# A change to a kernel

A Trainium2 kernel in raw Bass. Each change is traced through the code before it is run; then its result is given, and at the end why.

## The inputs

From the reference program:

~~~python
kernel_name = 'mk_decoder_preln_d2_seqx_r4_87e854'
~~~

The reference program's inputs, by name, type and shape:

~~~text
x: float32 [16, 256, 256]
ctx_1024: float32 [16, 256, 256]
fside_BxSxS2_0: float32 [16, 256, 256]
mask_BxS2_if1: int32 [16, 256]
L0_attn_q: float32 [256]
L0_attn_k: float32 [256]
L0_attn_log_decay: float32 [16]
L0_attn_norm_weight: float32 [256]
L0_attn_o_w: float32 [256, 256]
L0_xattn_Wq: float32 [256, 256]
L0_xattn_bq: float32 [256]
L0_xattn_Wk: float32 [256, 256]
L0_xattn_bk: float32 [256]
L0_xattn_Wv: float32 [256, 256]
L0_xattn_bv: float32 [256]
L0_xattn_Wo: float32 [256, 256]
L0_xattn_bo: float32 [256]
L0_ffn_gate_w: float32 [8, 256]
L0_ffn_w1: float32 [8, 256, 1024]
L0_ffn_b1: float32 [8, 1024]
L0_ffn_w2: float32 [8, 1024, 256]
L0_ffn_b2: float32 [8, 256]
L1_attn_ln1_g: float32 [256]
L1_attn_ln1_b: float32 [256]
L1_attn_ln2_g: float32 [256]
L1_attn_ln2_b: float32 [256]
L1_attn_time_decay: float32 [256]
L1_attn_time_first: float32 [256]
L1_attn_time_mix_k: float32 [256]
L1_attn_time_mix_v: float32 [256]
L1_attn_time_mix_r: float32 [256]
L1_attn_att_Wk: float32 [256, 256]
L1_attn_att_Wv: float32 [256, 256]
L1_attn_att_Wr: float32 [256, 256]
L1_attn_att_Wo: float32 [256, 256]
L1_attn_cm_k: float32 [256]
L1_attn_cm_r: float32 [256]
L1_attn_ffn_Wk: float32 [1024, 256]
L1_attn_ffn_Wr: float32 [256, 256]
L1_attn_ffn_Wv: float32 [256, 1024]
L1_xattn_Wq: float32 [256, 256]
L1_xattn_bq: float32 [256]
L1_xattn_Wk: float32 [256, 256]
L1_xattn_bk: float32 [256]
L1_xattn_Wv: float32 [256, 256]
L1_xattn_bv: float32 [256]
L1_xattn_Wo: float32 [256, 256]
L1_xattn_bo: float32 [256]
L1_xattn_lambda_bias: float32 []
L1_ffn_weight: float32 [256, 256]
L1_ffn_bias: float32 [256]
~~~

## The kernel

This version passes the check below. Parts that the changes do not touch are left out, as marked.

~~~python
from contextlib import ExitStack
import concourse.bass as bass
from concourse import mybir
F32 = mybir.dt.float32
BF16 = mybir.dt.bfloat16
F16 = mybir.dt.float16
FP8 = mybir.dt.float8e4
I32 = mybir.dt.int32
U32 = mybir.dt.uint32
ALU = mybir.AluOpType
ACT = mybir.ActivationFunctionType
AX = mybir.AxisListType
P = 128
B = 16
S = 256
D = 256
H = 16
DH = D // H
NT = B * S // P
TB = S // P
DC = D // P
E = 8
HID = 1024
HC = HID // P
LN_EPS = 1e-5
HEAD = 1
class Chain:
    def __init__(self, eng, sem):
        self.eng, self.sem, self.n = eng, sem, 0
    def done(self, ins):
        self.n += 1
        return ins.then_inc(self.sem, 1)
    def wait(self):
        self.eng.wait_ge(self.sem, self.n)
    def close(self):
        self.wait()
        self.eng.sem_clear(self.sem)
        self.n = 0
def wait_alone(eng, stood, *waits):
    for sem, n in waits:
        eng.wait_ge(sem, n + HEAD)
    eng.sem_inc(stood, 1)
def make_identity(pool, ident, sem, dtype_one=1.0):
    pool.memset(ident, 0.0).then_inc(sem, 1)
    pool.wait_ge(sem, 1 + HEAD)
    pool.affine_select(out=ident, in_=ident, compare_op=ALU.not_equal, fill=1.0, base=0,
                       pattern=[[-1, P]], channel_multiplier=1).then_inc(sem, 1)
# ... lines 48 to 52 left out
        for j, block in enumerate(blocks[g:g + 4]):
            last = pe.transpose(banks[n % len(banks)][:, j * P:(j + 1) * P], block, ident)
        last.then_inc(turned, 1)
def evacuate_blocks(act, dests, banks, turned, freed):
    for n, dest in enumerate(dests):
        act.wait_ge(turned, n + 1 + HEAD)
        act.activation(dest, banks[n % len(banks)][:, 0:dest.shape[-1]], ACT.Copy).then_inc(freed, 1)
# ... lines 60 to 64 left out
        last = dve.bn_aggr(aggr[:, t, :], stats[:, t, :])
    last.then_inc(measured, 1)
def inverse_root(pool, out, in_, scale, add, minus_half, summed, ready, turn, stood):
    pool.tensor_scalar(out, in_, scale, add, ALU.mult, ALU.add).then_inc(summed, 1)
    wait_alone(pool, stood, (summed, turn + 1))
    pool.tensor_tensor(out, out, minus_half, ALU.pow).then_inc(ready, 1)
def layer_norm_apply(dve, src, out, aggr, rstd, normed):
    for t in range(TB):
        last = dve.tensor_scalar(out(t), src(t), aggr[:, t, 0:1], rstd[:, t:t + 1], ALU.subtract, ALU.mult)
    last.then_inc(normed, 1)
# ... lines 75 to 78 left out
def turns(eng, drain=False, ahead=1):
    after = 1 if ahead == 1 else 3
# ... lines 81 to 88 left out
def has_next(b, ahead=1):
    return not isinstance(b, int) or b + ahead < B
def tile_of(X, b, t):
    return X[:, bass.ds(b * TB + t, 1), :].rearrange("p a d -> p (a d)")
OWN = ("chain_", "stood_", "loaded", "ctx_in", "raw_in", "zeroed", "scattered", "stored")
class Phase:
    def __init__(self, nc, name):
        self.nc, self.name, self.ctx, self.sems = nc, name, ExitStack(), []
# ... lines 97 to 103 left out
    def sb(self, name, shape, dt=F32):
        return self.ctx.enter_context(self.nc.sbuf_tensor(f"{self.name}_{name}", shape, dt))
    def ps(self, name, shape=(P, 512), dt=F32):
        return self.ctx.enter_context(self.nc.psum_tensor(f"{self.name}_{name}", list(shape), dt))
    def sem(self, name):
        self.sems.append(self.nc.alloc_semaphore(f"{self.name}_{name}"))
        return self.sems[-1]
    def own(self, name):
        sem = self.sem(name)
        self.no_head.append(sem)
        return sem
    def block(self):
        self.nc.all_engine_barrier()
        for sem in self.sems:
# ... lines 118 to 121 left out
def flat(ap):
    return ap.rearrange("p a b -> p (a b)")
def columns(vec):
    return vec.rearrange("(c p) -> p c", p=P)
def decay_attention(nc, ins, X, x):
    with Phase(nc, "dec") as ph:
        ident = ph.sb("ident", [P, P])
        groups = ph.sb("groups", [P, P])
        ones = ph.sb("ones", [P, 1])
        w_nat = ph.sb("w_nat", [P, DC, D])
# ... lines 132 to 139 left out
        xn = ph.sb("xn", [P, 2, TB, D])
        stats = ph.sb("stats", [P, TB, 6])
        aggr = ph.sb("aggr", [P, TB, 2])
        rstd = ph.sb("rstd", [P, TB])
# ... lines 144 to 148 left out
        minus_half = ph.sb("minus_half", [P, TB])
# ... lines 150 to 154 left out
        ident_ready, groups_ready = ph.sem("ident_ready"), ph.sem("groups_ready")
        turned, freed = ph.sem("turned"), ph.sem("freed")
        qk_ready, coef_sum, consts = ph.sem("qk_ready"), ph.sem("coef_sum"), ph.sem("consts")
        wt_ready = ph.sem("wt_ready")
        normed, turned_x, v_ready = ph.sem("normed"), ph.sem("turned_x"), ph.sem("v_ready")
        scanned, squared, y_ready, added = ph.sem("scanned"), ph.sem("squared"), ph.sem("y_ready"), ph.sem("added")
        measured, rstd_ready = ph.sem("measured"), ph.sem("rstd_ready")
        var_eps, mean_eps = ph.sem("var_eps"), ph.sem("mean_eps")
        sum_sq_ready, rms_ready = ph.sem("sum_sq_ready"), ph.sem("rms_ready")
        stood_p = ph.own("stood_p")
        chain_v, chain_a = ph.own("chain_v"), ph.own("chain_a")
        block = ph.block()
# ... lines 167 to 289 left out
            def measure(n):
                layer_norm_stats(dve, chain, lambda t: tile_of(X, n, t), stats, aggr, measured)
            def norm(n, s):
                dve.wait_ge(rstd_ready, n + 1 + HEAD)
                layer_norm_apply(dve, lambda t: tile_of(X, n, t), lambda t: xn[:, s, t, :], aggr, rstd, normed)
# ... lines 295 to 325 left out
PAIRS = H // 2
UNITS = TB * PAIRS
RB = 8
OFF = 1e30
VW = 2 * DH
HG = P // VW
def cross_attention(nc, ins, X, layer, causal):
    low = causal
    DT = BF16 if low else F32
    name = f"L{layer}_xattn_"
    with Phase(nc, f"xa{layer}") as ph:
        ident = ph.sb("ident", [P, P], F32)
        ident_d = ph.sb("ident_d", [P, P], DT) if low else ident
        w_nat = ph.sb("w_nat", [P, 4, DC, D])
        w = ph.sb("w", [P, 4, DC, D], DT)
        cols = ph.sb("cols", [P, 2, DC])
        cols_d = ph.sb("cols_d", [P, 2, DC])
        rows = ph.sb("rows", [P, 2, D])
        rows_d = ph.sb("rows_d", [P, 2, D], DT) if low else rows
        side = ph.sb("side", [P, 2, 4])
        parity = ph.sb("parity", [P, 2])
        q_bias = ph.sb("q_bias", [P, DC, 2])
        lam_b = ph.sb("lam_b", [P, 1])
        minus_half = ph.sb("minus_half", [P, TB])
        stats = ph.sb("stats", [P, TB, 6])
        aggr = ph.sb("aggr", [P, TB, 2])
        rstd = ph.sb("rstd", [P, TB])
        ctx = ph.sb("ctx", [P, 2, TB, D])
        ctx_d = ph.sb("ctx_d", [P, TB, D], DT) if low else None
        xn = ph.sb("xn", [P, TB, D], DT)
        xT = ph.sb("xT", [P, DC, S], DT)
        cT = ph.sb("cT", [P, DC, S], DT)
        raw = ph.sb("raw", [P, 2, S], I32) if causal else ph.sb("raw", [P, 2, TB, S])
        key_off = ph.sb("key_off", [P, 2, S]) if causal else None
        neg = ph.sb("neg", [P, 2, TB, S])
# ... lines 361 to 368 left out
        sc = ph.sb("sc", [P, RB, 2, S])
        nmax = ph.sb("nmax", [P, RB, 2])
        pr = ph.sb("pr", [P, RB, 2, S])
        prT = ph.sb("prT", [P, RB, 2, TB, P])
        sums = ph.sb("sums", [P, H // HG, P])
        inv = ph.sb("inv", [P, TB, H])
        o = ph.sb("o", [P, TB, D], DT)
        oT = ph.sb("oT", [P, DC, S], DT)
        y_r = ph.sb("y_r", [P, TB, D], DT) if low else None
        y_f = ph.sb("y_f", [P, TB, D], DT if low else F32)
        p_a = ph.ps("p_a")
        p_ad = p_a[:, :].bitcast(BF16)[:, 0:512] if low else p_a
        p_s = [ph.ps(f"p_s{i}") for i in range(4)]
        p_p = [ph.ps(f"p_p{i}") for i in range(2)]
        p_o = ph.ps("p_o")
# ... lines 384 to 394 left out
        ctx_in = [ph.own(f"ctx_in{s}") for s in range(2)]
        raw_in = [ph.own(f"raw_in{s}") for s in range(2)]
        block = ph.block()
# ... lines 398 to 404 left out
        def at(b, n):
            return isinstance(b, int) and b == n
# ... lines 407 to 410 left out
        def has_next(b):
            return not isinstance(b, int) or b < B - 1
        @block.sync
        def _(sp):
            def load(b, h, s):
                sp.dma_start(ctx[:, s, :, :], ins["ctx_1024"][bass.ds(b, 1), :, :].rearrange("a (t p) d -> p (a t) d", p=P)).then_inc(ctx_in[s], 16)
                if causal:
                    sp.dma_start(raw[:, s, :], ins["mask_BxS2_if1"][bass.ds(b, 1), :].rearrange("a k -> (a k)").partition_broadcast(P)).then_inc(raw_in[s], 16)
                else:
                    sp.dma_start(raw[:, s, :, :], ins["fside_BxSxS2_0"][bass.ds(b, 1), :, :].rearrange("a (t p) k -> p (a t) k", p=P)).then_inc(raw_in[s], 16)
# ... lines 421 to 487 left out
            def add(b):
                wait_alone(pool, stood_p, (y_biased, b + 1))
                pool.tensor_tensor(X[:, bass.ds(TB * b, TB), :], y_f[:, :, :], X[:, bass.ds(TB * b, TB), :], ALU.add).then_inc(added, 1)
# ... lines 491 to 504 left out
        def head(n, e):
            (c, odd), i = divmod(n % PAIRS // 2, 2), 2 * (n % 2) + e
            return H // DC * c + 2 * i + odd
        def scored_in(n, e, t):
            return p_s[2 * (n % 2) + e][:, 0:keys(t)]
        def copied(m):
            return (p_copied_a, (m + 1) // 2) if m % 2 else (p_copied_v, m // 2 + 1)
        @block.tensor
        def _(pe):
            def turn(tiles, done):
                for c in range(DC):
                    for t in range(TB):
                        last = pe.transpose(p_ad[:, c * S + t * P:c * S + (t + 1) * P], tiles(t)[:, c * P:(c + 1) * P], ident_d[:, :])
                last.then_inc(done, 1)
            def project(n, src, done):
                for oc in range(DC):
                    for ic in range(DC):
                        last = pe.matmul(p_a[:, oc * S:(oc + 1) * S], w[:, n, ic, oc * P:(oc + 1) * P],
                                         src[:, ic, :], start=(ic == 0), stop=(ic == DC - 1))
                last.then_inc(done, 1)
            def project_rows(src, n, done):
                for t in range(TB):
                    for ic in range(DC):
                        last = pe.matmul(p_a[:, t * D:(t + 1) * D], src[:, ic, t * P:(t + 1) * P], w[:, n, ic, :],
                                         start=(ic == 0), stop=(ic == DC - 1))
                last.then_inc(done, 1)
# ... lines 531 to 536 left out
            def project_keys(b):
                pe.wait_ge(c_ready, b + 1 + HEAD)
                project(1, cT, k_proj)
            def turn_x(b):
                pe.wait_ge(normed, b + 1 + HEAD)
                pe.wait_ge(k_read, b + 1 + HEAD)
                turn(lambda t: xn[:, t, :], turned_x)
            def project_queries(b):
                pe.wait_ge(x_ready, b + 1 + HEAD)
                project(0, xT, q_proj)
            def project_values(b):
                pe.wait_ge(q_read, b + 1 + HEAD)
                project_rows(cT, 2, v_proj)
# ... lines 550 to 592 left out
            def turn_sums(done):
                pe.wait_ge(sums_read, done + HEAD)
                for g in range(H // HG):
                    last = pe.transpose(p_a[:, g * P:(g + 1) * P], sums[:, g, :], ident[:, :])
                last.then_inc(sums_turned, 1)
# ... lines 598 to 655 left out
        def turned_unit(m):
            nk = keys(m % UNITS // PAIRS) // P
            return prT[:, m % RB, :, 0:nk, :], p_p[m % 2][:, :].rearrange("p (e k q) -> p e k q", e=2, k=TB)[:, :, 0:nk, :]
        @block.scalar
        def _(act):
            def read_x(b):
                act.wait_ge(turned_x, b + 1 + HEAD)
                if not at(b, 0):
                    act.wait_ge(q_proj, b + HEAD)
                act.activation(flat(xT[:, :, :]), p_ad[:, :], ACT.Copy).then_inc(x_ready, 1)
# ... lines 666 to 670 left out
            def read_queries(b, s):
# ... lines 672 to 676 left out
                else:
                    if not at(b, 0):
                        act.wait_ge(scored, UNITS * (b - 1) + HEAD)
                    for e in range(2):
                        for c in range(DC):
                            last = act.activation(q[:, s, e, c, :], p_a[:, c * S:(c + 1) * S], ACT.Identity,
                                                  bias=q_bias[:, c, e:e + 1], scale=parity[:, e:e + 1])
# ... lines 684 to 701 left out
            for b, h, s in turns(act, drain=True):
                for n in range(UNITS):
                    if at(b, B) and n > LAST:
                        break
                    if not at(b, B):
# ... lines 707 to 710 left out
                        for e in range(2):
                            last = act.activation(pr[:, n % RB, e, 0:keys(t)], sc[:, n % RB, e, 0:keys(t)], ACT.Exp,
                                                  bias=nmax[:, n % RB, e:e + 1], scale=-1.0)
# ... lines 714 to 748 left out
        def _(dve):
            chain = Chain(dve, chain_v)
            def measure(b):
                layer_norm_stats(dve, chain, lambda t: tile_of(X, b, t), stats, aggr, measured)
            def norm(b):
                dve.wait_ge(rstd_ready, b + 1 + HEAD)
                if not at(b, 0):
                    dve.wait_ge(turned_x, b + HEAD)
                layer_norm_apply(dve, lambda t: tile_of(X, b, t), lambda t: xn[:, t, :], aggr, rstd, normed)
            def read_context(b):
                dve.wait_ge(turned_c, b + 1 + HEAD)
                if not at(b, 0):
                    dve.wait_ge(v_proj, b + HEAD)
                dve.tensor_copy(flat(cT[:, :, :]), p_ad[:, :]).then_inc(c_ready, 1)
            def finish_keys(b, s):
# ... lines 764 to 782 left out
            def finish_values(b, s):
# ... lines 784 to 804 left out
            chain.wait()
            dve.sem_inc(consts, 1)
# ... lines 807 to 815 left out
            def normalise(t, done):
                dve.wait_ge(sums_turned, done + HEAD)
                heads = p_a[:, 0:H * VW].rearrange("p (h r) -> p h r", r=VW)
                chain.done(dve.reciprocal(inv[:, t, :], heads[:, :, DH]))
                chain.wait()
                for c in range(DC):
                    own = slice(H // DC * c, H // DC * (c + 1))
# ... lines 823 to 825 left out
                last.then_inc(o_ready, 1)
            for b, h, s in turns(dve, drain=True):
                for n in range(UNITS):
                    if at(b, B) and n > LAST:
                        break
                    if not at(b, B):
                        t = n // PAIRS
                        if n == 0:
                            dve.wait_ge(neg_ready, b + 1 + HEAD)
                            dve.sem_inc(stood_v, 1)
                        if live(b, n - RB):
                            wait_alone(dve, stood_v, (scored, UNITS * b + n + 1), (exped, UNITS * b + n - RB + 1))
                        else:
                            dve.wait_ge(scored, UNITS * b + n + 1 + HEAD)
                        for e in range(2):
                            last = dve.tensor_tensor_reduce(
                                out=sc[:, n % RB, e, 0:keys(t)], in0=scored_in(n, e, t),
                                in1=neg[:, s, t, 0:keys(t)], scale=1.0, scalar=3e38, op0=ALU.add, op1=ALU.min,
                                accum_out=nmax[:, n % RB, e:e + 1])
                        last.then_inc(shifted, 1)
                    m = n - TURN
                    if m % 2 == 0 and lagging(b, n, TURN):
                        dve.wait_ge(p_turned, UNITS * b + m + 1 + HEAD)
                        if live(b, m - RB):
                            dve.wait_ge(pv, UNITS * b + m - RB + 1 + HEAD)
                        dve.tensor_copy(*turned_unit(m)).then_inc(p_copied_v, 1)
                    if n == AT_C and has_next(b):
                        measure(b + 1)
                    if n == AT_C + 1 and has_next(b):
                        read_context(b + 1)
                    if n == AT_K and has_next(b):
                        norm(b + 1)
                    if n == AT_K + (2 if low else 1) and has_next(b):
                        finish_keys(b + 1, 1 - s)
                    if n == AT_S1 + 1 and has_before(b):
                        normalise(1, TB * b)
                    if n == AT_Y + (2 if low else 1) and has_before(b):
                        dve.wait_ge(y_read if low else y_ready, b + HEAD)
                        y_src = flat(y_r[:, :, :]) if low else p_a[:, :]
                        if not at(b, 1):
                            dve.wait_ge(added, b - 1 + HEAD)
                        for t in range(TB):
                            last = dve.tensor_tensor(y_f[:, t, :], y_src[:, t * D:(t + 1) * D], rows_d[:, 1, :], ALU.add)
                        last.then_inc(y_biased, 1)
                    if n == AT_Q + 2 and has_next(b) and low:
                        finish_queries(b + 1, 1 - s)
                    if n == AT_V + 1 and has_next(b) and not low:
                        finish_values(b + 1, 1 - s)
                    if n == AT_S0 + 1 and not at(b, B):
                        if has_before(b):
                            dve.wait_ge(turned_o, b + HEAD)
# ... lines 877 to 882 stand in the diff
NG = NBLK - NPAIR
MAXB = B * S // P
RING = 4
MID = B * S // 2
ROUND = 12582912.0
def experts_ffn(nc, ins, X, place_i, wt, rows_out):
    tokens = nc.dram_tensor("moe_tokens", (B * S, D), F32, kind="Internal").ap()
    with Phase(nc, "moe") as ph:
        ident = ph.sb("ident", [P, P])
        below = ph.sb("below", [P, P])
        ones = ph.sb("ones", [P, P])
        minus_half = ph.sb("minus_half", [P, TB])
# ... lines 895 to 899 left out
        stats = ph.sb("stats", [P, TB, 6])
        aggr = ph.sb("aggr", [P, TB, 2])
        rstd = ph.sb("rstd", [P, TB])
        XN_s = [ph.sb(f"XN_s{i}", [P, TB, D]) for i in range(2)]
        xT = ph.sb("xT", [P, 2, DC, S])
# ... lines 905 to 922 left out
        both = ph.sb("both", [P, NT, E])
        before = ph.sb("before", [P, NT, E])
# ... lines 925 to 931 left out
        base = ph.sb("base", [P, E])
# ... lines 933 to 940 left out
        row = ph.sb("row", [P, 2, NT])
# ... lines 942 to 957 left out
        s_ = {n: ph.own(n) if n.startswith(OWN) else ph.sem(n) for n in names}
# ... lines 959 to 962 left out
        block = ph.block()
# ... lines 964 to 971 left out
        def tiles(j):
            return 2 if not isinstance(j, int) or j < NPAIR else 1
# ... lines 974 to 980 left out
        def _(sp):
# ... lines 982 to 997 left out
        def _(pool):
# ... lines 999 to 1010 left out
            chain.done(pool.affine_select(out=below[:, :], in_=ones[:, :], compare_op=ALU.is_gt, fill=0.0, base=0,
                                          pattern=[[1, P]], channel_multiplier=-1))
# ... lines 1013 to 1038 left out
        def _(pe):
# ... lines 1040 to 1161 left out
            def measure(n):
                layer_norm_stats(dve, chain, lambda t: tile_of(X, n, t), stats, aggr, s_["measured"])
# ... lines 1164 to 1168 left out
                layer_norm_apply(dve, lambda t: tile_of(X, n, t), lambda t: XN_s[s][:, t, :], aggr, rstd, s_["normed"])
# ... lines 1170 to 1280 left out
        ident = ph.sb("ident", [P, P])
        minus_half = ph.sb("minus_half", [P, 2, TB])
        w_nat = ph.sb("w_nat", [P, 5, DC, D])
# ... lines 1284 to 1291 left out
        at = {n: i for i, n in enumerate(vec_names)}
# ... lines 1293 to 1297 left out
        stats = ph.sb("stats", [P, 2, TB, 6])
        aggr = ph.sb("aggr", [P, 2, TB, 2])
# ... lines 1300 to 1330 left out
        inv = ph.sb("inv", [P, DC, S])
# ... lines 1332 to 1347 left out
        s_ = {n: ph.own(n) if n.startswith(OWN) else ph.sem(n) for n in names}
        fetched = [ph.own(f"loaded_got{s}") for s in range(2)]
        block = ph.block()
        n_blocks = (5 * 4 + 16 + 16) // 4
        def since(b, n):
            return not isinstance(b, int) or b >= n
# ... lines 1354 to 1425 left out
                pool.tensor_tensor(X[:, bass.ds(TB * b, TB), :], X[:, bass.ds(TB * b, TB), :], g[:, :, :], ALU.add).then_inc(s_["added"], 1)
# ... lines 1427 to 1471 left out
            def turn(src, bank, done):
                for c in range(DC):
                    for t in range(TB):
                        last = pe.transpose(bank[:, c * S + t * P:c * S + (t + 1) * P], src[:, t, c * P:(c + 1) * P], ident[:, :])
                last.then_inc(done, 1)
# ... lines 1477 to 1506 left out
            def turn_x(n, m):
                pe.wait_ge(s_["yn_ready"], n + 1 + HEAD)
                if m is not None:
                    pe.wait_ge(s_["xc_ready"], m + HEAD)
                turn(yn, p_t, s_["turned_x"])
# ... lines 1512 to 1572 left out
                norm_x(n, 0, lambda t: tile_of(Y, n, t), s_["y_ready"])
# ... lines 1574 to 1658 left out
            dve.sem_inc(s_["consts"], 1)
# ... lines 1660 to 1691 left out
                    dve.sem_inc(s_["stood_v"], 1)
# ... lines 1693 to 1697 left out
                    dve.sem_inc(s_["stood_v"], 1)
# ... lines 1699 to 1704 left out
                    dve.sem_inc(s_["stood_v"], 1)
# ... lines 1706 to 1713 left out
                dve.sem_inc(s_["stood_v"], 1)
# ... lines 1715 to 1741 left out
                        dve.tensor_tensor(tile_of(Y, b, t), p_y[:, t * D:(t + 1) * D], tile_of(Y, b, t), ALU.add).then_inc(s_["x_ready"], 1)
# ... lines 1743 to 1767 left out
def float8_ffn(nc, ins, X, out):
    FAR = 128.0
    with Phase(nc, "ffn") as ph:
        ident = ph.sb("ident", [P, P])
        ident_b = ph.sb("ident_b", [P, P], BF16)
        minus_half = ph.sb("minus_half", [P, TB])
        w_nat = ph.sb("w_nat", [P, DC, D])
# ... lines 1775 to 1781 left out
        bias = ph.sb("bias", [P, D])
        stats = ph.sb("stats", [P, TB, 6])
        aggr = ph.sb("aggr", [P, TB, 2])
        rstd = ph.sb("rstd", [P, TB])
        xn = ph.sb("xn", [P, TB, D])
        x8 = ph.sb("x8", [P, TB, D], FP8)
        xq = ph.sb("xq", [P, 2, TB, D], BF16)
        xT = ph.sb("xT", [P, 2, DC, S], BF16)
# ... lines 1790 to 1795 left out
        s_ = {n: ph.own(n) if n.startswith(OWN) else ph.sem(n) for n in names}
        block = ph.block()
        @block.sync
        def _(sp):
# ... lines 1800 to 1807 left out
        def _(pool):
# ... lines 1809 to 1823 left out
                pool.tensor_tensor(X[:, bass.ds(TB * b, TB), :], y[:, s, :, :], X[:, bass.ds(TB * b, TB), :], ALU.add).then_inc(s_["added"], 1)
        @block.tensor
        def _(pe):
# ... lines 1827 to 1857 left out
        def _(act):
            act.wait_ge(s_["w_turned"], 1 + HEAD)
            act.activation(flat(wt[:, :, :]), p_t[0][:, 0:512], ACT.Copy).then_inc(s_["wt_ready"], 1)
            def read_input(n, s):
                act.wait_ge(s_["turned_x"], n + 1 + HEAD)
                if not first(n):
                    act.wait_ge(s_["y_ready"], n - 1 + HEAD)
                act.activation(flat(xT[:, s, :, :]), p_t[s][:, 0:512], ACT.Copy).then_inc(s_["xT_ready"], 1)
            def read_product(n, s):
                act.wait_ge(s_["y_ready"], n + 1 + HEAD)
                if not first(n):
                    act.wait_ge(s_["biased"], n - 1 + HEAD)
                act.activation(flat(y16[:, s, :, :]), p_y[s][:, :], ACT.Copy).then_inc(s_["y_read"], 1)
# ... lines 1871 to 1879 left out
        def _(dve):
            chain = Chain(dve, s_["chain_v"])
            def step(ins_):
                chain.done(ins_)
                chain.wait()
# ... lines 1885 to 1897 left out
            dve.sem_inc(s_["w_ready"], 1)
            chain.close()
            def measure(n):
                layer_norm_stats(dve, chain, lambda t: tile_of(X, n, t), stats, aggr, s_["measured"])
            def norm(n):
                dve.wait_ge(s_["rstd_ready"], n + 1 + HEAD)
                for t in range(TB):
                    chain.done(dve.tensor_scalar(xn[:, t, :], tile_of(X, n, t), aggr[:, t, 0:1], rstd[:, t:t + 1], ALU.subtract, ALU.mult))
                chain.wait()
            def quantise(n, s):
                step(dve.tensor_copy(x8[:, :, :], xn[:, :, :], saturate=False))
                if not first(n):
                    dve.wait_ge(s_["turned_x"], n - 1 + HEAD)
# ... lines 1911 to 1916 left out
            chain.close()
            for b, h, s in turns(dve, ahead=3):
                if has_next(b, 2):
                    norm(b + 2)
                    quantise(b + 2, s)
                if has_next(b, 3):
                    measure(b + 3)
                dve.wait_ge(s_["y_read"], b + 1 + HEAD)
                if not first(b):
                    dve.wait_ge(s_["added"], b - 1 + HEAD)
                last = dve.tensor_tensor(y[:, s, :, :], y16[:, s, :, :], bias[:, :].unsqueeze(1).broadcast_to([P, TB, D]), ALU.add)
                last.then_inc(s_["biased"], 1)
                chain.close()
            dve.wait_ge(s_["added"], B + HEAD)
def build(nc, ins, out):
    with ExitStack() as ctx:
        X = ctx.enter_context(nc.sbuf_tensor("X", [P, NT, D], F32))
        decay_attention(nc, ins, X, ins["x"])
        cross_attention(nc, ins, X, 0, True)
        place_i = ctx.enter_context(nc.sbuf_tensor("place_i", [P, 2, NT], U32))
        wt = ctx.enter_context(nc.sbuf_tensor("wt", [P, 2, NT], F32))
# ... lines 1938 to 1944 stand in the diff
    "L0_attn_q", "L0_attn_k", "L0_attn_log_decay", "L0_attn_norm_weight", "L0_attn_o_w",
    "L0_xattn_Wq", "L0_xattn_bq", "L0_xattn_Wk", "L0_xattn_bk", "L0_xattn_Wv", "L0_xattn_bv", "L0_xattn_Wo", "L0_xattn_bo",
    "L0_ffn_gate_w", "L0_ffn_w1", "L0_ffn_b1", "L0_ffn_w2", "L0_ffn_b2",
    "L1_attn_ln1_g", "L1_attn_ln1_b", "L1_attn_ln2_g", "L1_attn_ln2_b", "L1_attn_time_decay", "L1_attn_time_first",
    "L1_attn_time_mix_k", "L1_attn_time_mix_v", "L1_attn_time_mix_r",
    "L1_attn_att_Wk", "L1_attn_att_Wv", "L1_attn_att_Wr", "L1_attn_att_Wo", "L1_attn_cm_k", "L1_attn_cm_r",
    "L1_attn_ffn_Wk", "L1_attn_ffn_Wr", "L1_attn_ffn_Wv",
    "L1_xattn_Wq", "L1_xattn_bq", "L1_xattn_Wk", "L1_xattn_bk", "L1_xattn_Wv", "L1_xattn_bv", "L1_xattn_Wo", "L1_xattn_bo",
    "L1_xattn_lambda_bias", "L1_ffn_weight", "L1_ffn_bias",
]
def kernel(**inputs):
# ... lines 1956 to 1959 left out
    arrays, ins = {}, {}
    for name in _INS:
# ... lines 1962 to 1964 left out
        ins[name] = nc.dram_tensor(f"in_{name}_dram", a.shape, mybir.dt.from_np(a.dtype), kind="ExternalInput").ap()
# ... lines 1966 to 1969 left out
~~~

## The check

Each version is built for the chip and then run in the instruction-level simulator with its race detector on. The run must end, and the outputs must be finite and agree with the reference within bounds. A version can fail by a data race, a semaphore race, a deadlock, NaN or inf, wrong values, a read of memory that it has not written, or a refusal by the build. The simulator fills memory that was never written with NaN and refuses most reads of bytes that still belong to an earlier tile.

## Change 1, to the kernel above

~~~diff
--- before.py
+++ after.py
@@ -877,6 +877,451 @@
                         normalise(0, TB * b + 1)
                 chain.close()
             dve.wait_ge(added, B + HEAD)
+STEP = 4
+STEPS = UNITS // STEP
+def biased_attention(nc, ins, X):
+    name = "L1_xattn_"
+    with Phase(nc, "xb") as ph:
+        ident = ph.sb("ident", [P, P])
+        w_nat = ph.sb("w_nat", [P, 4, DC, D])
+        w = ph.sb("w", [P, 4, DC, D])
+        cols = ph.sb("cols", [P, 2, DC])
+        rows = ph.sb("rows", [P, 2, D])
+        side = ph.sb("side", [P, 2, 4])
+        parity = ph.sb("parity", [P, 2])
+        q_bias = ph.sb("q_bias", [P, DC, 2])
+        lam_b = ph.sb("lam_b", [P, 1])
+        minus_half = ph.sb("minus_half", [P, TB])
+        stats = ph.sb("stats", [P, TB, 6])
+        aggr = ph.sb("aggr", [P, TB, 2])
+        rstd = ph.sb("rstd", [P, TB])
+        ctx = ph.sb("ctx", [P, 2, TB, D])
+        xn = ph.sb("xn", [P, TB, D])
+        xT = ph.sb("xT", [P, DC, S])
+        cT = ph.sb("cT", [P, DC, S])
+        raw = ph.sb("raw", [P, 2, TB, S])
+        neg = ph.sb("neg", [P, 2, TB, S])
+        q = ph.sb("q", [P, 2, 2, DC, S])
+        k = ph.sb("k", [P, 2, DC, S])
+        v = ph.sb("v", [P, 2, TB, H, VW])
+        sc = ph.sb("sc", [P, RB, 2, S])
+        nmax = ph.sb("nmax", [P, RB, 2])
+        pr = ph.sb("pr", [P, RB, 2, S])
+        prT = ph.sb("prT", [P, RB, 2, TB, P])
+        sums = ph.sb("sums", [P, H // HG, P])
+        inv = ph.sb("inv", [P, TB, H])
+        o = ph.sb("o", [P, TB, D])
+        oT = ph.sb("oT", [P, DC, S])
+        y_f = ph.sb("y_f", [P, TB, D])
+        p_a = ph.ps("p_a")
+        p_s = [ph.ps(f"p_s{i}") for i in range(4)]
+        p_p = [ph.ps(f"p_p{i}") for i in range(2)]
+        p_o = ph.ps("p_o")
+        names = ("loaded_w loaded_c ident_ready turned freed consts ones_set measured var_eps rstd_ready normed turned_c turned_x "
+                 "c_ready x_ready k_proj q_proj v_proj k_ready q_ready v_ready neg_ready scored shifted exped p_turned p_copied_a p_copied_v "
+                 "pv sums_read sums_turned o_ready turned_o oT_ready y_ready y_biased added chain_v chain_p stood_v stood_p").split()
+        s_ = {n: ph.own(n) if n.startswith(OWN) else ph.sem(n) for n in names}
+        ctx_in = [ph.own(f"ctx_in{s}") for s in range(2)]
+        raw_in = [ph.own(f"raw_in{s}") for s in range(2)]
+        block = ph.block()
+        def at(b, n):
+            return isinstance(b, int) and b == n
+        def since(b, n):
+            return not isinstance(b, int) or b >= n
+        def runs(b):
+            return not at(b, B)
+        def has_next(b):
+            return not isinstance(b, int) or b < B - 1
+        def unit_before(b, g, lag):
+            return STEP * (g - lag) if (g >= lag and runs(b)) or (g < lag and since(b, 1)) else None
+        def pool_of(m):
+            return p_s[2 * (m % 2)], p_s[2 * (m % 2) + 1]
+        def copied(m):
+            return (s_["p_copied_a"], (m + 1) // 2) if m % 2 else (s_["p_copied_v"], m // 2 + 1)
+        @block.sync
+        def _(sp):
+            def load(b, h, s):
+                sp.dma_start(ctx[:, s, :, :], ins["ctx_1024"][bass.ds(b, 1), :, :].rearrange("a (t p) d -> p (a t) d", p=P)).then_inc(ctx_in[s], 16)
+                sp.dma_start(raw[:, s, :, :], ins["fside_BxSxS2_0"][bass.ds(b, 1), :, :].rearrange("a (t p) k -> p (a t) k", p=P)).then_inc(raw_in[s], 16)
+            load(0, 0, 0)
+            for n, m in enumerate(("Wq", "Wk", "Wv", "Wo")):
+                sp.dma_start(w_nat[:, n, :, :], ins[name + m].rearrange("(c p) d -> p c d", p=P)).then_inc(s_["loaded_w"], 16)
+            with nc.allow_non_contiguous_dma(reason="vectors of 256 numbers"):
+                for n, m in enumerate(("bq", "bk")):
+                    sp.dma_start(cols[:, n, :], columns(ins[name + m])).then_inc(s_["loaded_c"], 16)
+                for n, m in enumerate(("bv", "bo")):
+                    sp.dma_start(rows[:, n, :], ins[name + m].partition_broadcast(P)).then_inc(s_["loaded_c"], 16)
+                sp.dma_start(lam_b[:, :], ins["L1_xattn_lambda_bias"].partition_broadcast(P)).then_inc(s_["loaded_c"], 16)
+            for b, h, s in turns(sp):
+                if has_next(b):
+                    if since(b, 1):
+                        sp.wait_ge(s_["turned_c"], b + HEAD)
+                        sp.wait_ge(s_["neg_ready"], b + HEAD)
+                    load(b + 1, h + s, 1 - s)
+        @block.gpsimd
+        def _(pool):
+            make_identity(pool, ident[:, :], s_["ident_ready"])
+            chain = Chain(pool, s_["chain_p"])
+            pool.wait_ge(s_["ident_ready"], 2 + HEAD)
+            chain.done(pool.memset(minus_half[:, :], -0.5))
+            chain.done(pool.memset(v[:, :, :, :, :], 1.0))
+            chain.done(pool.memset(side[:, :, :], -1.0 / DH ** 0.5))
+            chain.wait()
+            for n in range(2):
+                chain.done(pool.affine_select(out=side[:, n, :], in_=side[:, n, :], compare_op=ALU.is_ge, fill=0.0,
+                                              base=-DH * n, pattern=[[-2 * DH, 4]], channel_multiplier=1))
+            chain.wait()
+            for n in range(2):
+                chain.done(pool.affine_select(out=side[:, n, :], in_=side[:, n, :], compare_op=ALU.is_ge, fill=0.0,
+                                              base=DH * n + DH - 1, pattern=[[2 * DH, 4]], channel_multiplier=-1))
+            chain.wait()
+            pool.sem_inc(s_["ones_set"], 1)
+            def prepare(b, h, s):
+                wait_alone(pool, s_["stood_p"], (s_["measured"], b + 1))
+                inverse_root(pool, rstd[:, :], aggr[:, :, 1], 1.0, LN_EPS, minus_half[:, :], s_["var_eps"], s_["rstd_ready"], b, s_["stood_p"])
+                pool.wait_ge(raw_in[s], 16 * h + 16)
+                if since(b, 2):
+                    pool.wait_ge(s_["shifted"], UNITS * (b - 1) + HEAD)
+                pool.sem_inc(s_["stood_p"], 1)
+                pool.tensor_scalar(neg[:, s, :, :], raw[:, s, :, :], lam_b[:, 0:1], None, ALU.mult).then_inc(s_["neg_ready"], 1)
+            def add(b):
+                wait_alone(pool, s_["stood_p"], (s_["y_biased"], b + 1))
+                pool.tensor_tensor(X[:, bass.ds(TB * b, TB), :], y_f[:, :, :], X[:, bass.ds(TB * b, TB), :], ALU.add).then_inc(s_["added"], 1)
+            pool.wait_ge(s_["consts"], 1 + HEAD)
+            prepare(0, 0, 0)
+            chain.close()
+            for b, h, s in turns(pool, drain=True):
+                if has_next(b):
+                    prepare(b + 1, h + s, 1 - s)
+                if since(b, 1):
+                    add(b - 1)
+        def head(n, e):
+            (c, odd), i = divmod(n % PAIRS // 2, 2), 2 * (n % 2) + e
+            return H // DC * c + 2 * i + odd
+        def scored_in(n, e):
+            half = n % STEP // 2
+            return p_s[2 * (n % 2) + e][:, half * S:(half + 1) * S]
+        @block.tensor
+        def _(pe):
+            def turn(tiles, done):
+                for c in range(DC):
+                    for t in range(TB):
+                        last = pe.transpose(p_a[:, c * S + t * P:c * S + (t + 1) * P], tiles(t)[:, c * P:(c + 1) * P], ident[:, :])
+                last.then_inc(done, 1)
+            def project(n, src, done):
+                for oc in range(DC):
+                    for ic in range(DC):
+                        last = pe.matmul(p_a[:, oc * S:(oc + 1) * S], w[:, n, ic, oc * P:(oc + 1) * P],
+                                         src[:, ic, :], start=(ic == 0), stop=(ic == DC - 1))
+                last.then_inc(done, 1)
+            def project_rows(src, n, done):
+                for t in range(TB):
+                    for ic in range(DC):
+                        last = pe.matmul(p_a[:, t * D:(t + 1) * D], src[:, ic, t * P:(t + 1) * P], w[:, n, ic, :],
+                                         start=(ic == 0), stop=(ic == DC - 1))
+                last.then_inc(done, 1)
+            def turn_context(n, h, s):
+                pe.wait_ge(ctx_in[s], 16 * h + 16)
+                turn(lambda t: ctx[:, s, t, :], s_["turned_c"])
+            def project_keys(n):
+                pe.wait_ge(s_["c_ready"], n + 1 + HEAD)
+                project(1, cT, s_["k_proj"])
+            def turn_x(n):
+                pe.wait_ge(s_["normed"], n + 1 + HEAD)
+                pe.wait_ge(s_["k_ready"], n + 1 + HEAD)
+                turn(lambda t: xn[:, t, :], s_["turned_x"])
+            def project_queries(n):
+                pe.wait_ge(s_["x_ready"], n + 1 + HEAD)
+                project(0, xT, s_["q_proj"])
+            def project_values(n):
+                pe.wait_ge(s_["q_ready"], n + 1 + HEAD)
+                project_rows(cT, 2, s_["v_proj"])
+            def scores(b, s, g):
+                t, c = divmod(g, DC)
+                if g == 0:
+                    pe.wait_ge(s_["q_ready"], b + 1 + HEAD)
+                    pe.wait_ge(s_["k_ready"], b + 1 + HEAD)
+                if g > 0 or since(b, 1):
+                    pe.wait_ge(s_["shifted"], UNITS * b + STEP * g + HEAD)
+                for odd in range(2):
+                    for r in range(4):
+                        last = pe.matmul(p_s[r][:, odd * S:(odd + 1) * S], q[VW * r:VW * (r + 1), s, odd, c, t * P:(t + 1) * P],
+                                         k[VW * r:VW * (r + 1), s, c, :], start=True, stop=True)
+                        if r % 2:
+                            last.then_inc(s_["scored"], 1)
+            def turn_unit(b, m):
+                pe.wait_ge(s_["exped"], UNITS * b + m + 1 + HEAD)
+                if m >= 2 or since(b, 1):
+                    former, count = copied(m - 2)
+                    pe.wait_ge(former, UNITS // 2 * b + count + HEAD)
+                for e in range(2):
+                    for kt in range(TB):
+                        last = pe.transpose(p_p[m % 2][:, (e * TB + kt) * P:(e * TB + kt + 1) * P],
+                                            pr[:, m % RB, e, kt * P:(kt + 1) * P], ident[:, :])
+                last.then_inc(s_["p_turned"], 1)
+            def sum_units(b, s, m):
+                t, j = divmod(m % UNITS, PAIRS)
+                for own, count in (copied(m), copied(m + 1)):
+                    pe.wait_ge(own, UNITS // 2 * b + count + HEAD)
+                if j == 0:
+                    if t == 0:
+                        pe.wait_ge(s_["v_ready"], b + (0 if m < 0 else 1) + HEAD)
+                    if m < 0 or t > 0 or since(b, 1):
+                        pe.wait_ge(s_["sums_read"], TB * b + m // PAIRS + HEAD)
+                for kt in range(TB):
+                    for d in range(2):
+                        for e in range(2):
+                            i = 2 * d + e
+                            last = pe.matmul(p_o[i * VW:(i + 1) * VW, j // 2 * P:(j // 2 + 1) * P], v[:, s, kt, head(m + d, e), :],
+                                             prT[:, (m + d) % RB, e, kt, :], start=(kt == 0), stop=(kt == TB - 1))
+                        if kt == TB - 1:
+                            last.then_inc(s_["pv"], 1)
+            def turn_sums(done):
+                pe.wait_ge(s_["sums_read"], done + HEAD)
+                for g in range(H // HG):
+                    last = pe.transpose(p_a[:, g * P:(g + 1) * P], sums[:, g, :], ident[:, :])
+                last.then_inc(s_["sums_turned"], 1)
+            pe.wait_ge(s_["ident_ready"], 2 + HEAD)
+            pe.wait_ge(s_["ones_set"], 1 + HEAD)
+            pe.wait_ge(s_["loaded_w"], 64)
+            blocks = [w_nat[:, n, ot, ct * P:(ct + 1) * P] for n in range(4) for ct in range(DC) for ot in range(DC)]
+            transpose_blocks(pe, blocks, p_s, ident[:, :], s_["turned"], s_["freed"])
+            pe.wait_ge(s_["freed"], 4 + HEAD)
+            pe.wait_ge(s_["consts"], 1 + HEAD)
+            turn_context(0, 0, 0)
+            project_keys(0)
+            turn_x(0)
+            project_queries(0)
+            project_values(0)
+            for b, h, s in turns(pe, drain=True):
+                for g in range(STEPS):
+                    if runs(b):
+                        scores(b, s, g)
+                    if g == 3 and since(b, 1):
+                        if has_next(b):
+                            pe.wait_ge(s_["v_ready"], b + 2 + HEAD)
+                        else:
+                            pe.wait_ge(s_["o_ready"], TB * (b - 1) + 1 + HEAD)
+                        turn_sums(TB * b)
+                    m = unit_before(b, g, 1)
+                    if m is not None:
+                        turn_unit(b, m)
+                        turn_unit(b, m + 1)
+                    if g == 0 and has_next(b):
+                        if since(b, 2):
+                            pe.wait_ge(s_["y_biased"], b - 1 + HEAD)
+                        else:
+                            pe.wait_ge(s_["v_ready"], b + 1 + HEAD)
+                        turn_context(b + 1, h + s, 1 - s)
+                    if g == 1 and has_next(b):
+                        if since(b, 1):
+                            pe.wait_ge(s_["o_ready"], TB * (b - 1) + 1 + HEAD)
+                        project_keys(b + 1)
+                    if g == 2 and has_next(b):
+                        project_queries(b + 1)
+                    if g == 3 and since(b, 1):
+                        pe.wait_ge(s_["o_ready"], TB * b + HEAD)
+                        turn(lambda t: o[:, t, :], s_["turned_o"])
+                    if m is not None:
+                        turn_unit(b, m + 2)
+                        turn_unit(b, m + 3)
+                    if g == 0 and since(b, 1):
+                        if has_next(b):
+                            pe.wait_ge(s_["c_ready"], b + 2 + HEAD)
+                        else:
+                            pe.wait_ge(s_["y_biased"], b - 1 + HEAD)
+                        turn_sums(TB * (b - 1) + 1)
+                    if g == 1 and has_next(b):
+                        turn_x(b + 1)
+                    if g == 2 and has_next(b):
+                        project_values(b + 1)
+                    if g == 3 and since(b, 1):
+                        pe.wait_ge(s_["oT_ready"], b + HEAD)
+                        project_rows(oT, 3, s_["y_ready"])
+                    m = unit_before(b, g, 2)
+                    if m is not None:
+                        sum_units(b, s if m >= 0 else 1 - s, m)
+                        sum_units(b, s if m >= 0 else 1 - s, m + 2)
+        def turned_unit(m):
+            return prT[:, m % RB, :, :, :], p_p[m % 2][:, :].rearrange("p (e k q) -> p e k q", e=2, k=TB)
+        @block.scalar
+        def _(act):
+            def read_x(n):
+                act.wait_ge(s_["turned_x"], n + 1 + HEAD)
+                if since(n, 1):
+                    act.wait_ge(s_["q_proj"], n + HEAD)
+                act.activation(flat(xT[:, :, :]), p_a[:, :], ACT.Copy).then_inc(s_["x_ready"], 1)
+            def read_queries(n, s):
+                act.wait_ge(s_["q_proj"], n + 1 + HEAD)
+                if since(n, 1):
+                    act.wait_ge(s_["scored"], UNITS * (n - 1) + HEAD)
+                for e in range(2):
+                    for c in range(DC):
+                        last = act.activation(q[:, s, e, c, :], p_a[:, c * S:(c + 1) * S], ACT.Identity,
+                                              bias=q_bias[:, c, e:e + 1], scale=parity[:, e:e + 1])
+                last.then_inc(s_["q_ready"], 1)
+            def copy_unit(b, m):
+                act.wait_ge(s_["p_turned"], UNITS * b + m + 1 + HEAD)
+                if m >= RB or since(b, 1) and (m >= 0 or since(b, 2) or m + UNITS >= RB):
+                    act.wait_ge(s_["pv"], UNITS * b + m - RB + 1 + HEAD)
+                act.activation(*turned_unit(m), ACT.Copy).then_inc(s_["p_copied_a"], 1)
+            def read_sums(b, t):
+                act.wait_ge(s_["pv"], UNITS * b + PAIRS * (t + 1) + HEAD)
+                if t == 1 or since(b, 1):
+                    act.wait_ge(s_["sums_turned"], TB * b + t + HEAD)
+                act.activation(flat(sums[:, :, :]), p_o[:, :], ACT.Copy).then_inc(s_["sums_read"], 1)
+            act.wait_ge(s_["loaded_w"], 64)
+            evacuate_blocks(act, [flat(w[:, n, :, :]) for n in range(4)], p_s, s_["turned"], s_["freed"])
+            act.wait_ge(s_["consts"], 1 + HEAD)
+            read_x(0)
+            read_queries(0, 0)
+            for b, h, s in turns(act, drain=True):
+                for g in range(STEPS):
+                    if g == 0 and since(b, 1):
+                        read_sums(b - 1, 0)
+                    if g == 2 and since(b, 1):
+                        read_sums(b - 1, 1)
+                    m = unit_before(b, g, 1)
+                    for u in range(STEP):
+                        n = STEP * g + u
+                        if runs(b):
+                            act.wait_ge(s_["shifted"], UNITS * b + n + 1 + HEAD)
+                            if n >= RB or since(b, 1):
+                                act.wait_ge(s_["p_turned"], UNITS * b + n - RB + 1 + HEAD)
+                            for e in range(2):
+                                last = act.activation(pr[:, n % RB, e, :], sc[:, n % RB, e, :], ACT.Exp,
+                                                      bias=nmax[:, n % RB, e:e + 1], scale=-1.0)
+                            last.then_inc(s_["exped"], 1)
+                        if m is not None and u in (0, 2):
+                            copy_unit(b, m + u + 1)
+                        if g == 2 and u == 1 and has_next(b):
+                            read_queries(b + 1, 1 - s)
+                        if g == 3 and u == 0 and since(b, 1):
+                            act.wait_ge(s_["turned_o"], b + HEAD)
+                            if since(b, 2):
+                                act.wait_ge(s_["y_ready"], b - 1 + HEAD)
+                            act.activation(flat(oT[:, :, :]), p_a[:, :], ACT.Copy).then_inc(s_["oT_ready"], 1)
+                    if g == 1 and has_next(b):
+                        read_x(b + 1)
+        @block.vector
+        def _(dve):
+            chain = Chain(dve, s_["chain_v"])
+            def measure(n):
+                layer_norm_stats(dve, chain, lambda t: tile_of(X, n, t), stats, aggr, s_["measured"])
+            def norm(n):
+                dve.wait_ge(s_["rstd_ready"], n + 1 + HEAD)
+                if since(n, 1):
+                    dve.wait_ge(s_["turned_x"], n + HEAD)
+                layer_norm_apply(dve, lambda t: tile_of(X, n, t), lambda t: xn[:, t, :], aggr, rstd, s_["normed"])
+            def read_context(n):
+                dve.wait_ge(s_["turned_c"], n + 1 + HEAD)
+                if since(n, 1):
+                    dve.wait_ge(s_["v_proj"], n + HEAD)
+                dve.tensor_copy(flat(cT[:, :, :]), p_a[:, :]).then_inc(s_["c_ready"], 1)
+            def finish_keys(n, s):
+                dve.wait_ge(s_["k_proj"], n + 1 + HEAD)
+                if since(n, 1):
+                    dve.wait_ge(s_["scored"], UNITS * (n - 1) + HEAD)
+                for c in range(DC):
+                    last = dve.tensor_scalar(k[:, s, c, :], p_a[:, c * S:(c + 1) * S], cols[:, 1, c:c + 1], None, ALU.add)
+                last.then_inc(s_["k_ready"], 1)
+            def finish_values(n, s):
+                dve.wait_ge(s_["v_proj"], n + 1 + HEAD)
+                if since(n, 1):
+                    dve.wait_ge(s_["pv"], UNITS * (n - 1) + HEAD)
+                for t in range(TB):
+                    last = dve.tensor_tensor(v[:, s, t, :, 0:DH], p_a[:, t * D:(t + 1) * D].rearrange("p (h r) -> p h r", r=DH),
+                                             rows[:, 0, :].rearrange("p (h r) -> p h r", r=DH), ALU.add)
+                last.then_inc(s_["v_ready"], 1)
+            def shift_unit(b, s, n):
+                t = n // PAIRS
+                if n == 0:
+                    dve.wait_ge(s_["neg_ready"], b + 1 + HEAD)
+                    dve.sem_inc(s_["stood_v"], 1)
+                if n >= RB or since(b, 1):
+                    wait_alone(dve, s_["stood_v"], (s_["scored"], UNITS * b + n // STEP * STEP + STEP), (s_["exped"], UNITS * b + n - RB + 1))
+                else:
+                    dve.wait_ge(s_["scored"], UNITS * b + n // STEP * STEP + STEP + HEAD)
+                for e in range(2):
+                    last = dve.tensor_tensor_reduce(
+                        out=sc[:, n % RB, e, :], in0=scored_in(n, e), in1=neg[:, s, t, :], scale=1.0, scalar=3e38,
+                        op0=ALU.add, op1=ALU.min, accum_out=nmax[:, n % RB, e:e + 1])
+                last.then_inc(s_["shifted"], 1)
+            def copy_unit(b, m):
+                dve.wait_ge(s_["p_turned"], UNITS * b + m + 1 + HEAD)
+                if m >= RB or since(b, 1):
+                    dve.wait_ge(s_["pv"], UNITS * b + m - RB + 1 + HEAD)
+                dve.tensor_copy(*turned_unit(m)).then_inc(s_["p_copied_v"], 1)
+            def normalise(b, t):
+                dve.wait_ge(s_["sums_turned"], TB * b + t + 1 + HEAD)
+                if t == 0 and since(b, 1):
+                    dve.wait_ge(s_["turned_o"], b + HEAD)
+                heads = p_a[:, 0:H * VW].rearrange("p (h r) -> p h r", r=VW)
+                chain.done(dve.reciprocal(inv[:, t, :], heads[:, :, DH]))
+                chain.wait()
+                for c in range(DC):
+                    own = slice(H // DC * c, H // DC * (c + 1))
+                    last = dve.tensor_tensor(o[:, t, c * P:(c + 1) * P].rearrange("p (i o r) -> p o i r", o=2, r=DH),
+                                             heads[:, own, 0:DH].rearrange("p (o i) r -> p o i r", o=2),
+                                             inv[:, t, own].rearrange("p (o i) -> p o i", o=2).unsqueeze(3).broadcast_to([P, 2, HG, DH]), ALU.mult)
+                last.then_inc(s_["o_ready"], 1)
+            def bias_output(b):
+                dve.wait_ge(s_["y_ready"], b + 1 + HEAD)
+                if since(b, 1):
+                    dve.wait_ge(s_["added"], b + HEAD)
+                for t in range(TB):
+                    last = dve.tensor_tensor(y_f[:, t, :], p_a[:, t * D:(t + 1) * D], rows[:, 1, :], ALU.add)
+                last.then_inc(s_["y_biased"], 1)
+            dve.wait_ge(s_["loaded_c"], 16 * 5)
+            dve.wait_ge(s_["ones_set"], 1 + HEAD)
+            chain.done(dve.tensor_reduce(parity[:, :], side[:, :, :], AX.X, ALU.add))
+            chain.wait()
+            for e in range(2):
+                chain.done(dve.tensor_scalar(q_bias[:, :, e], cols[:, 0, :], parity[:, e:e + 1], None, ALU.mult))
+            chain.done(dve.tensor_scalar(lam_b[:, :], lam_b[:, :], -1.0, None, ALU.mult))
+            chain.wait()
+            dve.sem_inc(s_["consts"], 1)
+            measure(0)
+            norm(0)
+            read_context(0)
+            finish_keys(0, 0)
+            finish_values(0, 0)
+            chain.close()
+            for b, h, s in turns(dve, drain=True):
+                for g in range(STEPS):
+                    m = unit_before(b, g, 1)
+                    if g == 3 and has_next(b):
+                        finish_values(b + 1, 1 - s)
+                    if runs(b):
+                        shift_unit(b, s, STEP * g)
+                    if m is not None:
+                        copy_unit(b, m)
+                    if g == 1 and has_next(b):
+                        norm(b + 1)
+                    if g == 3 and since(b, 1):
+                        normalise(b - 1, 1)
+                    if runs(b):
+                        shift_unit(b, s, STEP * g + 1)
+                    if g == 0 and has_next(b):
+                        read_context(b + 1)
+                    if g == 1 and has_next(b):
+                        finish_keys(b + 1, 1 - s)
+                    if m is not None and g != 0:
+                        copy_unit(b, m + 2)
+                    if runs(b):
+                        shift_unit(b, s, STEP * g + 2)
+                    if m is not None and g == 0:
+                        copy_unit(b, m + 2)
+                    if runs(b):
+                        shift_unit(b, s, STEP * g + 3)
+                    if g == 0 and since(b, 1):
+                        normalise(b - 1, 0)
+                    if g == 0 and has_next(b):
+                        measure(b + 1)
+                    if g == 3 and since(b, 1):
+                        bias_output(b - 1)
+                chain.close()
+            dve.wait_ge(s_["added"], B + HEAD)
 SLOTS = 2 * B * S
 NBLK = SLOTS // P + E - 1
 NPAIR = (SLOTS // P - E) // 2
@@ -1938,7 +2383,7 @@
         rows_out = nc.dram_tensor("moe_rows_out", (NBLK * P, D), F32, kind="Internal").ap()
         experts_ffn(nc, ins, X, place_i, wt, rows_out)
         time_channel_mix(nc, ins, X, place_i, wt, rows_out)
-        cross_attention(nc, ins, X, 1, False)
+        biased_attention(nc, ins, X)
         float8_ffn(nc, ins, X, out)
 _INS = [
     "x", "ctx_1024", "fside_BxSxS2_0", "mask_BxS2_if1",
~~~

### Trace

**Step 1. The hunks.**
- Hunk 1 adds `STEP = 4`, `STEPS = 4` and `biased_attention`. It touches new SBUF tensors under phase `xb`, eight PSUM tensors (`p_a`, `p_s` x4, `p_p` x2, `p_o`), semaphores `s_`, `ctx_in`, `raw_in`, and programs for all five engines.
- Hunk 2 replaces `cross_attention(nc, ins, X, 1, False)` with `biased_attention(nc, ins, X)`.

**Step 2. Space and names.** PSUM: 1+4+2+1 = 8 banks of 512 fp32, exactly 16 KiB. SBUF: `sc`, `pr`, `prT` are 16 KiB each, `q`, `v`, `w`, `w_nat` 8 KiB each, the rest about 35 KiB; with X at 32 KiB this stays well below 208 KiB. `loaded_c` receives five DMAs, and `16 * 5` is waited without HEAD because the `loaded` prefix makes it own; `loaded_w` gets 64 likewise.

**Step 3. Head mapping.** UNITS is 16, PAIRS 8. `scores` at g=1 gives t=0, c=1. Unit 6 gives 6%8//2 = 3, so (c, odd) = (1, 1), and `scored_in` takes half 6%4//2 = 1: they agree. Bank 2*(n%2)+e equals r. `p_o` quadrant i=2d+e and column group j//2 = 2c+odd lead, after `turn_sums`, to index 8c+4*odd+i; `normalise` reads "(o i)" and writes "(i o r)", giving head 8c+2i+odd, the same as `head`. Signs: `side` carries -1/sqrt(DH), `lam_b` is negated, the min is kept in `nmax`, and exp(-sc+nmax) is exp(score-max).

**Step 4. Can the PE write a `p_s` bank while VectorE reads its other half?** Each bank now holds two heads. The Trainium skill's PSUM page says two engines on one bank and quadrant collide even at disjoint columns. `shift_unit` waits `n // STEP * STEP + STEP`; for unit 0 that is 4, so all eight matmuls are done (r=1 and r=3 increment, twice each). The PE waits `shifted` at 16b+4g before the next step. The four row tiles go to four different banks. No overlap remains.

**Step 5. `p_a` in a middle trip, b=5.** Write and release pairs in PE order:
- `turn_context(6)` waits `y_biased` 4, which is `bias_output(3)`, the last reader, from trip 4.
- `turn_sums(9)` waits `c_ready` 7, so `read_context(6)` is done.
- `project_keys(6)` waits `o_ready` 9, left by `normalise(4, 0)`.
- `turn_x(6)` waits `k_ready` 7; `project_queries` waits `x_ready` 7; `project_values` waits `q_ready` 7.
- `turn_sums(10)` waits `v_ready` 7; the turn of `o` waits `o_ready` 10; `project_rows(oT, ...)` waits `oT_ready` 5.

Every handover names its reader.

**Step 6. `p_a` at the ends.** At b=0, `turn_context(1)` waits `v_ready` 1, and no sums turn. At b=1 as an integer the wait is `v_ready` 2. The lines of `turns` are left out, so b=1 might be symbolic, making `y_biased` 0 trivial; then `scores(1, 0)` still waits `shifted` 16, and VectorE ran `finish_values(1)` before unit 12 in its FIFO. At b=15, `turn_sums(29)` waits `y_biased` 14 and `turn_sums(30)` waits `o_ready` 29. At b=16, these are 15 and 31, then `turn` waits 32. All are produced.

**Step 7. Ring slots.** Does `copied` hold for negative m? For m=-4 it gives -1, so 8b-1, the seventh even unit of b-1, which is unit 12: correct. `prT` slot for m=0 at b=1 waits `pv` 9, unit 8, summed at the end of PE g=0. At b=0, m=8 waits `pv` 1, from g=2. `pr` waits `p_turned` at n-RB+1, `sc` and `nmax` wait `exped` at n-RB+1. `pv` is incremented once per d, twice per call, matching units.

**Step 8. Accumulation in `p_o`.** The kt loop is outermost, leaving four groups open at once. Each has its own 32-partition quadrant i, and the Trainium skill's PSUM page calls groups in different quadrants independent. A later j starts only after the earlier columns are complete. Before reuse, m=0 waits `sums_read` 2b and m=-8 waits 2b-1, the proper reads. `sums` itself is rewritten only after `sums_turned` 2b+t.

**Step 9. Can g=1 and g=2 block?** At g=1 the PE waits `o_ready` (VectorE, end of g=0), then turns 2 and 3, needing copies 0 and 1; VectorE copies 0 after unit 4, ScalarE copies 1 after exp 4, both supplied. `turn_x` needs `norm`, whose `rstd_ready` follows `measure` at the end of g=0. `finish_keys` precedes VectorE copy 2, and turn 2 precedes `turn_x`: no ring. At g=2, ScalarE copies 5 before `read_queries`; `project_queries` needs only `x_ready` from the end of g=1, and turn 7 needs copy 5.

**Step 10. Can g=3 or g=0 block?** At g=3 `finish_values` comes first on VectorE and `project_values` was issued at g=2. The sums turn precedes turn 8, copy 8, `normalise(b-1, 1)`, then the turn of `o`; ScalarE copies 9 before waiting `turned_o`; VectorE copy 10 needs turn 10, issued after the turn of `o`, already released. At g=0 copy -2 is deferred past unit 2, and turn -2 needs copies -4 and -3 only. In the drain trip only g=0 and g=1 have units, and `added` reaches 16.

**Step 11. Remaining buffers and first reads.** `q`, `k` wait `scored` 16(n-1), `v` waits `pv` 16(n-1), `xT` waits `q_proj`, `cT` waits `v_proj`, `xn` waits `turned_x`, `oT` waits `y_ready`, `y_f` waits `added`. `o` waits `turned_o` at t=0, and t=1 follows in order. `neg` waits `shifted` 16(b'-1) for its slot two trips back. The load of slot 1-s waits `turned_c` b and `neg_ready` b. The ones in `v` precede `finish_values` through `ones_set`; `lam_b` and `q_bias` precede use through `consts`; `w` through `freed` 4. GpSimd operands are all SBUF. VectorE ops take one PSUM input each. `reciprocal` feeding the multiply is covered by `chain.wait()`.

**Step 12. Weighing.** No fault survives. The riskiest new access is the two-head sharing of each `p_s` bank, closed by the rounded-up `scored` wait together with `pe.wait_ge(s_["shifted"], UNITS * b + STEP * g + HEAD)`. The unseen `turns` and `layer_norm_stats` leave some doubt, as does a possible later rebinding of `STEP` in left-out lines. The forecast is a pass.

Verdict before the run: it passes the check (chance of passing: 85 in 100).

### Result

The version passed the check. It also gave the right result on a Trainium2 chip.

## Why change 1 passed

A near version failed with a data race:

~~~text
PsumBankConflict: PSUM bank conflict (core 0): DVE READ(xb_p_s0) and the earlier PE WRITE(xb_p_s0) both use PSUM bank 1, partitions 0-31, and nothing orders them: the earlier instruction is PE instruction #5469 and engine DVE is only synchronized with PE instructions through #5466.
Prior Instruction I-11430 :  PE Matmult out=[dt.float32@xb_p_s0_set+256:[[512, 128], [1, 256]]] in=[dt.float32@xb_k_set:[[1024, 32], [1, 256]], dt.float32@xb_q_set+512:[[2048, 32], [1, 128]]] start_tensor_calc=True stop_tensor_calc=True tile_size=(32, 128) tile_position=(0, 0) 
[cut]
~~~

From that version to this one:

~~~diff
--- before.py
+++ after.py
@@ -1042,7 +1042,7 @@
                     pe.wait_ge(s_["q_ready"], b + 1 + HEAD)
                     pe.wait_ge(s_["k_ready"], b + 1 + HEAD)
+                if g > 0 or since(b, 1):
+                    pe.wait_ge(s_["shifted"], UNITS * b + STEP * g + HEAD)
                 for odd in range(2):
-                    if g > 0 or since(b, 1):
-                        pe.wait_ge(s_["shifted"], UNITS * b + STEP * (g - 1) + 2 * odd + 2 + HEAD)
                     for r in range(4):
                         last = pe.matmul(p_s[r][:, odd * S:(odd + 1) * S], q[VW * r:VW * (r + 1), s, odd, c, t * P:(t + 1) * P],
@@ -1240,7 +1240,7 @@
                     dve.sem_inc(s_["stood_v"], 1)
                 if n >= RB or since(b, 1):
-                    wait_alone(dve, s_["stood_v"], (s_["scored"], UNITS * b + n + 1), (s_["exped"], UNITS * b + n - RB + 1))
+                    wait_alone(dve, s_["stood_v"], (s_["scored"], UNITS * b + n // STEP * STEP + STEP), (s_["exped"], UNITS * b + n - RB + 1))
                 else:
-                    dve.wait_ge(s_["scored"], UNITS * b + n + 1 + HEAD)
+                    dve.wait_ge(s_["scored"], UNITS * b + n // STEP * STEP + STEP + HEAD)
                 for e in range(2):
                     last = dve.tensor_tensor_reduce(
~~~

The place most likely to break is a `p_s` bank. `scores` now puts two heads into each, through `odd * S:(odd + 1) * S`, so different columns of one bank are written and read for different units. The deciding rule is on the PSUM page: two engines on one bank and quadrant at once collide, even at disjoint columns. The message enforces the same.

Two waits keep the engines apart. VectorE waits `n // STEP * STEP + STEP`, so for unit 0 it waits for 4, which is all eight matmuls of the step. The PE waits `UNITS * b + STEP * g` before either half is rewritten, so all four units have been read.

The near version waited for `n + 1` on VectorE and per `odd` on the PE. Its message names a PE write at `xb_p_s0_set+256`, tile position (0, 0), which is r=0 of odd=1, against a VectorE read of `xb_p_s0`. VectorE is ordered only through #5466, and the write is #5469, three later. That fits r=1 of odd=0, the first `scored` increment, followed by r=2, r=3 and then this write. The VectorE instruction is cut, so unit 0 of a step is likely. Both waits were widened. Widening only one was not run.

The trace in hindsight. Step 4 decided it: it asked whether the PE can write one half of a bank while VectorE reads the other, and closed it with the rounded `scored` wait and the `shifted` wait, the very lines that differ in the near version.

One detail of Step 10 is off: `turn_unit` for unit -2 waits through `copied(m - 2)` for copy -4 alone, and copy -3 is what the turn of unit -1 waits for; the conclusion there stands. Recounted: 4 `scored` increments per step, `y_biased` 4 and `o_ready` 9 and 10 at b=5, `copied(-4)` giving 8b-1, and `pv` 9 for m=0 at b=1.

Step 12 left doubt over the unseen `turns` and `layer_norm_stats`. Step 6 met the first by treating b=1 as possibly symbolic. The pass settles both for the simulator, and the stated chip run gave the right result too.

To carry over. When a change packs two results into one PSUM bank and quadrant that another engine reads, check that every read there is ordered against every write, for instance by a reader that waits for every write of the current round and a writer that waits for every read of the last, since disjoint columns do not separate engines.
